# Low-part subtraction of z moved from the Vector engine to GpSimd, interleaved with the degree-diagonal loop

A Trainium2 kernel in raw Bass, reviewed for correctness before it was run.

## The reference

~~~python
import numpy as np
import jax
import jax.numpy as jnp
def _softmax(x, axis=-1):
    return jax.nn.softmax(x, axis=axis)
def _gelu(x):
    return jax.nn.gelu(x, approximate=True)
def _silu(x):
    return jax.nn.silu(x)
def _sigmoid(x):
    return jax.nn.sigmoid(x)
def _layernorm(x, axis=-1, eps=1e-5):
    m = jnp.mean(x, axis=axis, keepdims=True)
    v = jnp.var(x, axis=axis, keepdims=True)
    return (x - m) / jnp.sqrt(v + eps)
def _scatter_add(tgt, idx, src, axis=0):
    return tgt.at[idx].add(src)
def _segment_sum(src, seg, n):
    return jax.ops.segment_sum(src, seg, n)
kernel_name = 'mk_adj_preln_d1_adj_128_6d1711'
def setup_inputs(seed: int = 0):
    np.random.seed(seed)
    _w = jnp.asarray
    def _rec_inputs():
        import jax
        import jax.numpy as jnp
        _gk = jax.random.key(seed)
        x = -9.806e-05 + 1 * jax.random.normal(jax.random.fold_in(_gk, 1), (8192, 128), jnp.float32)
        _w = (1.0 + jnp.arange(8192, dtype=jnp.float32)) ** -0.5
        _w = _w / _w.mean()
        _pij = jnp.clip(0.000488281 * _w[:, None] * _w[None, :], 0.0, 1.0)
        _a = jax.random.uniform(jax.random.fold_in(_gk, 2), (8192, 8192)) < _pij
        _a = jnp.logical_or(_a, jnp.eye(8192, dtype=bool))
        _af = _a.astype(jnp.float32)
        _af = _af * jax.random.uniform(jax.random.fold_in(_gk, 3), (8192, 8192), jnp.float32, 0.05, 1)
        adj = _af
        return x, adj
    x, adj = _rec_inputs()
    def _L0_gnn_setup():
        import jax, jax.numpy as jnp
        import numpy as np
        def _lap_mul(A, x):
            d = 1.0 / jnp.sqrt(jnp.sum(A, axis=-1))
            return d[:, None] * (A @ (d[:, None] * x))
        key = jax.random.key(seed)
        k1, k2, k3, k4, k5, k6 = jax.random.split(key, 6)
        N, D_IN, D_OUT = (4096, 128, 128)
        x = jax.random.normal(k1, (N, D_IN), dtype=jnp.float32)
        A = jax.random.uniform(k2, (N, N), dtype=jnp.float32)
        s1 = 1.0 / np.sqrt(D_IN)
        W1 = jax.random.uniform(k3, (D_IN, D_OUT), minval=-s1, maxval=s1, dtype=jnp.float32)
        b1 = jax.random.uniform(k4, (D_OUT,), minval=-s1, maxval=s1, dtype=jnp.float32)
        W2 = jax.random.uniform(k5, (D_IN, D_OUT), minval=-s1, maxval=s1, dtype=jnp.float32)
        b2 = jax.random.uniform(k6, (D_OUT,), minval=-s1, maxval=s1, dtype=jnp.float32)
        return {'x': x, 'A': A, 'W1': W1, 'b1': b1, 'W2': W2, 'b2': b2, 'sigma': 1, 'k': 4}
    _L0_gnn_all = _L0_gnn_setup()
    _L0_gnn_in = {k: v for k, v in _L0_gnn_all.items() if k in ('W1', 'b1', 'W2', 'b2', )}
    del _L0_gnn_all
    return {
        "x": x,
        "adj": adj,
        "L0_gnn_W1": _L0_gnn_in["W1"],
        "L0_gnn_b1": _L0_gnn_in["b1"],
        "L0_gnn_W2": _L0_gnn_in["W2"],
        "L0_gnn_b2": _L0_gnn_in["b2"],
    }
def reference(x, adj, L0_gnn_W1, L0_gnn_b1, L0_gnn_W2, L0_gnn_b2):
    import jax
    import jax.numpy as jnp
    def _L0_gnn_ref(x, A, W1, b1, W2, b2, sigma, k):
        import jax, jax.numpy as jnp
        import numpy as np
        def _lap_mul(A, x):
            d = 1.0 / jnp.sqrt(jnp.sum(A, axis=-1))
            return d[:, None] * (A @ (d[:, None] * x))
        z = _lap_mul(A, x) @ W1 + b1
        z = jax.nn.leaky_relu(z, negative_slope=0.1)
        sq = jnp.sum(z * z, axis=-1)
        d2 = sq[:, None] + sq[None, :] - 2.0 * (z @ z.T)
        d2 = jnp.maximum(d2, 0.0)
        S = jnp.sqrt(d2 + 1e-10)
        S = jnp.exp(-S / (2.0 * sigma))
        order = jnp.argsort(-S, axis=-1)
        ranks = jnp.argsort(order, axis=-1)
        S = jnp.where(ranks < k, S, 0.0)
        A2 = S + A
        out = _lap_mul(A2, x) @ W2 + b2
        return out
    h = jnp.maximum(_layernorm(x, axis=-1), 0.0)
    x = x + _L0_gnn_ref(h, adj, L0_gnn_W1, L0_gnn_b1, L0_gnn_W2, L0_gnn_b2, 1, 4)
    return x
_drawn_inputs = setup_inputs
def setup_inputs(seed=0):
    import zlib
    import numpy as np
    out = dict(_drawn_inputs(seed))
    spreads = {}
    factors = {}
    for name, (base, spread) in spreads.items():
        noise = np.random.default_rng([zlib.crc32(name.encode()), seed]).standard_normal(out[name].shape)
        drawn = base * np.exp(spread * noise) if base else spread * noise
        out[name] = jnp.asarray(drawn.astype(out[name].dtype))
    for name, factor in factors.items():
        out[name] = (out[name] * factor).astype(out[name].dtype)
    return out
~~~

## The kernel before

This version passed the check below.

Parts that the change does not touch are left out, as marked.

~~~python
from contextlib import ExitStack
import concourse.bass as bass
import concourse.mybir as mybir
import numpy as np
P = 128
N = 8192
D = 128
TILES = N // P
SLAB = 512
SLABS = N // SLAB
QT = SLAB // P
QUADS = TILES // QT
GROUPS = 8
SPG = SLABS // GROUPS
QPG = QUADS // GROUPS
PREPS = 4
PREP_SLABS = PREPS
PREP_TILES = TILES // PREPS
BATCHES = QUADS // PREPS
PREP_FIRST = 2
PARTS = 4
PART_QUADS = QUADS // PARTS
PART_TILES = TILES // PARTS
RING = 4
BLOCK = QT * SLAB
HALVES = 2
HALF = BLOCK // HALVES
HIGHS = 4
TOPK = 4
PADT = 2
CHUNKS = (((4, False, True), (3, True, False), (4, False, True), (3, True, False), (2, False, False)),
          ((3, True, True), (4, False, True), (3, True, False), (4, False, False), (2, True, False)))
NCHUNKS = len(CHUNKS[0])
CLAMPS = 2
assert all(sum(c[0] for c in cs) == SLABS and sum(c[2] for c in cs) == CLAMPS for cs in CHUNKS)
EARLY = PART_TILES + 4
EARLY_SLABS = (TILES - EARLY) // QT
LAST_QUADS = QUADS - PART_QUADS
EPS_LN = 1e-5
EPS_DIST = 1e-10
SLOPE = 0.1
def build(nc, x, at_blocks, w1, b1, w2, b2, out, w_table, hw2_table, partials):
    f32, f32r, bf16, u32 = mybir.dt.float32, mybir.dt.float32r, mybir.dt.bfloat16, mybir.dt.uint32
    ALU = mybir.AluOpType
    ACT = mybir.ActivationFunctionType
    AX = mybir.AxisListType
    ds = bass.ds
    x_tiles = x.rearrange("(t p) d -> p t d", p=P)
    out_tiles = out.rearrange("(t p) d -> p t d", p=P)
    hw2_tiles = hw2_table.rearrange("(t p) d -> p t d", p=P)
    w_tiles = w_table.rearrange("(t p) d -> p t d", p=P)
    def known(g):
        return QPG * g
    def order1(g):
        n = known(g)
        at_pos = [QUADS - 2 * (n - i) + 1 if g == 1 else (i + 1) * QUADS // n - 1 for i in range(n)]
        others = iter(range(n, QUADS))
        return [(at_pos.index(pos), True) if pos in at_pos else (next(others), False) for pos in range(QUADS)]
    def mults_through(g, pos):
        return sum(mult for _, mult in order1(g)[:pos + 1])
    def mults_before(g):
        return sum(SPG * known(i) for i in range(g))
    MULTS1 = mults_before(GROUPS)
    READS1 = SLABS * QUADS
    blocks2 = [(slab, q) for slab in range(SLABS) for q in range(known(slab // SPG), QUADS)]
    start2 = [[b[0] for b in blocks2].index(slab) for slab in range(SLABS)] + [len(blocks2)]
    READS2 = len(blocks2)
    READS3 = SLABS * PART_QUADS
    assert READS1 % RING == 0 and READS2 % RING == 0 and PART_QUADS == RING == QT
    ADDS = QUADS - 1
    GATHERS = QT * TOPK
    CONSTANTS = 12
    ADD_CREDIT = RING
    MULT_CREDIT = RING
    HALF_CREDIT = HALVES * RING
    TURN = 1
    ctx = ExitStack()
    with ctx:
        def sb(name, shape, dt=f32):
            return ctx.enter_context(nc.sbuf_tensor(name, shape, dt))
        def sem(name):
            return ctx.enter_context(nc.semaphore(name))
        place = [-(-nc.sbuf_base // 32) * 32]
        def room(nbytes):
            place[0] += nbytes
            return place[0] - nbytes
        def at(offset, name, shape, dt=f32):
            return nc.alloc_sbuf_tensor_at(name, shape, dt, offset=offset)
        def sb(name, shape, dt=f32):
            size = int(np.prod(shape[1:])) * {f32: 4, f32r: 4, u32: 4, bf16: 2}[dt]
            return at(room(-(-size // 32) * 32), name, shape, dt)
        r1 = room(4 * (N + PADT * P))
        xu = at(r1, "xu", [P, N])
        z_hi = at(r1, "z_hi", [P, N + PADT * P], f32r)
        w_hi = at(r1, "w_hi", [P, TILES, D], f32r)
        r2 = room(4 * (N + PADT * P))
        acc = at(r2, "acc", [P, BLOCK])
        half = at(r2 + 8192, "half", [P, BLOCK // 2])
        colsum = at(r2 + 12288, "colsum", [P, SLAB])
        hs = at(r2 + 14336, "hs", [P, QT, D])
        hT = at(r2 + 16384, "hT", [P, QT * P])
        square = at(r2 + 18432, "square", [P, PREP_TILES, D])
        hw2_out = at(r2 + 18432, "hw2_out", [P, PREP_TILES, D])
        z_lo = at(r2, "z_lo", [P, N + PADT * P], f32r)
        w_lo = at(r2, "w_lo", [P, TILES, D], f32r)
        r3 = room(4 * N)
        hw1 = at(r3, "hw1", [P, TILES, D])
        y_lo = at(r3, "y_lo", [P, TILES, D], f32r)
        row0 = at(r3, "row0", [P, N])
        w_all = at(r3, "w_all", [P, TILES, D])
        r4 = room(4 * N)
        y_hi = at(r4, "y_hi", [P, TILES, D], f32r)
        row1 = at(r4, "row1", [P, N])
        gat = at(r4, "gat", [P, QT * TOPK * D])
        near = at(r4 + 8192, "near", [P, QT * D])
        oT = at(r4 + 10240, "oT", [P, SLAB])
        xs = at(r4 + 12288, "xs", [P, QT * D])
        mix = at(r4 + 14336, "mix", [P, QT * D])
        outs = at(r4 + 16384, "outs", [P, QT * D])
        part_in = at(r4 + 18432, "part_in", [P, SLAB])
        part_late = at(r4 + 20480, "part_late", [P, (SLABS - EARLY_SLABS) * SLAB])
        rows = [row0, row1]
        r5 = room(4 * RING * BLOCK)
        ring = at(r5, "ring", [P, RING, BLOCK])
        ring_lo = at(r5, "ring_lo", [P, RING, BLOCK], f32r)
        ra = room(4 * HIGHS * HALF)
        a_hi = at(ra, "a_hi", [P, HIGHS, HALF], f32r)
        w_first = at(ra, "w_first", [P, PART_TILES, D])
        part_out = at(ra + 8192, "part_out", [P, SLAB])
        nsq = sb("nsq", [P, N], bf16)
        r6 = room(6 * 4 * SLAB)
        diag = at(r6, "diag", [P, SLAB])
        d_row = at(r6 + 2048, "d_row", [P, SLAB])
        u_sum = at(r6 + 4096, "u_sum", [P, SLAB])
        z_slab = at(r6 + 6144, "z_slab", [P, SLAB])
        zsq = at(r6 + 8192, "zsq", [P, SLAB])
        rest = at(r6 + 10240, "rest", [P, SLAB])
# ... lines 138 to 144 left out
        top_i = [at(r6 + 6336 + 32 * u, f"top_i{u}", [P, 8], u32) for u in range(2)]
        sq_mid = sb("sq_mid", [P, SLAB], bf16)
        ident = sb("ident", [P, P])
        ones = sb("ones", [P, P])
        neg_ones = sb("neg_ones", [P, P])
        part_rows = sb("part_rows", [P, P], bf16)
        w12 = sb("w12", [P, 2, D])
        b1c = sb("b1c", [P, 1])
        b2row = sb("b2row", [P, D])
        b2all = sb("b2all", [P, D])
        eps_ln = sb("eps_ln", [P, 1])
        eps_dist = sb("eps_dist", [P, 1])
        mean = sb("mean", [P, PREP_TILES])
        var = sb("var", [P, PREP_TILES])
        std = sb("std", [P, PREP_TILES])
        rowsum = sb("rowsum", [P, TILES])
        root = sb("root", [P, TILES])
        newton = sb("newton", [P, TILES])
        inverse = sb("inverse", [P, TILES])
        deg = sb("deg", [P, TILES])
        deg2 = sb("deg2", [P, TILES])
        near_sum = sb("near_sum", [P, TILES])
        nsq_col = sb("nsq_col", [P, TILES])
        sq_col = sb("sq_col", [P, TILES])
        assert place[0] <= nc.sbuf_usable_end
        xn = xu[:, :].rearrange("p (t d) -> p t d", d=D)
        psum = ctx.enter_context(nc.psum_tensor("psum", [P, 8 * SLAB], f32))
        def bank(i, n=1):
            return psum[:, i * SLAB:(i + n) * SLAB]
        row_ps = bank(7)[:, 0:TILES]
        const_made = sem("const_made")
# ... lines 176 to 197 left out
        hw_saved = sem("hw_saved")
        hw2_stored = sem("hw2_stored")
        hw2_loaded = sem("hw2_loaded")
        folded = sem("folded")
# ... lines 202 to 216 left out
        zsq_made = sem("zsq_made")
        z_hi_made = sem("z_hi_made")
        z_made = sem("z_made")
        sq_ps = sem("sq_ps")
        sq_hi_made = sem("sq_hi_made")
# ... lines 222 to 258 left out
        def split2(k):
            return k, 16 * ((READS1 + k) // RING + 1), k % RING, k
        def early(slab, pos):
            return (slab * PART_QUADS + (READS2 + pos),
                    slab * (16 * PART_QUADS // RING) + 16 * ((READS1 + READS2 + pos) // RING + 1), pos % RING)
        def split3(slab, pos):
            return (slab * LAST_QUADS + (READS2 + READS3 + pos),
                    slab * (16 * LAST_QUADS // RING) + 16 * ((READS1 + READS2 + READS3 + pos) // RING + 1),
                    pos % RING, slab * LAST_QUADS + (READS2 + pos))
# ... lines 268 to 273 left out
        def each_tile(eng, tile):
            with eng.Fori(0, PART_TILES // 2 + 1) as pair:
                for u in range(2):
                    tile(lambda k, c=0, u=u: pair * (2 * k) + (u * k + c), u)
            for t in range(PART_TILES + 2, EARLY):
                tile(lambda k, c=0, t=t: t * k + c, t % 2, single=t)
            with eng.Fori(0, EARLY_SLABS) as slab:
                for q in range(QT):
                    tile(lambda k, c=0, q=q: slab * (QT * k) + ((EARLY + q) * k + c), q % 2, slab=slab, q=q)
        block = ctx.enter_context(nc.Block())
        @block.sync
        def _(sp):
# ... lines 286 to 293 left out
            for g in range(GROUPS):
                with sp.Fori(SPG * g, SPG * (g + 1)) as slab:
                    for pos in range(QUADS):
                        if pos < RING:
# ... lines 298 to 341 left out
            load_early(0)
            sp.wait_ge(hw2_stored, 16 * PREPS)
            sp.dma_start(w_first[:, :, :], hw2_tiles[:, 0:PART_TILES, :]).then_inc(hw2_loaded, 16)
            store_w(0)
            with sp.Fori(1, EARLY_SLABS + 1) as slab:
                load_early(slab)
                store_part(slab - 1)
            sp.wait_ge(row_free, 2 + TILES - 1)
            for part in range(1, PARTS):
# ... lines 351 to 353 left out
                sp.dma_start(w_all[:, t, :], hw2_tiles[:, t, :]).then_inc(hw2_loaded, 16)
            with sp.Fori(EARLY_SLABS + 2, SLABS - 1) as slab:
                load_early(slab)
            for part in range(1, PARTS):
                store_w(part)
            load_early(SLABS - 1)
            for pos in range(LAST_QUADS):
                reload(0, pos)
                if pos == RING:
                    sp.wait_ge(part_saved, SLABS + TURN)
                    sp.dma_start(partials[:, EARLY_SLABS * SLAB:], part_late[:, :]).then_inc(part_stored, 16)
            sp.wait_ge(part_stored, 16 * (EARLY_SLABS + 1 + TURN))
            load_part(0)
            for pos in range(LAST_QUADS):
                reload(1, pos)
                if pos == PART_QUADS:
                    load_x(0)
                if pos == PART_QUADS + 3:
                    sp.wait_ge(oT_ps, 1)
                    load_part(1)
            with sp.Fori(2, SLABS) as slab:
                for pos in range(LAST_QUADS):
                    reload(slab, pos)
                    if pos == PART_QUADS:
                        wait_alone(sp, outs_made, slab - 1)
                        store_out(slab - 2)
                    if pos == PART_QUADS + 2:
                        wait_alone(sp, out_stored, (slab - 1) * 16)
                        load_x(slab - 1)
                    if pos == PART_QUADS + 3:
                        wait_alone(sp, oT_ps, slab)
                        load_part(slab)
            sp.wait_ge(outs_made, SLABS - 1)
            store_out(SLABS - 2)
            sp.wait_ge(out_stored, 16 * (SLABS - 1))
            load_x(SLABS - 1)
            sp.wait_ge(outs_made, SLABS)
            store_out(SLABS - 1)
            sp.wait_ge(w_stored, 16 * PARTS)
            sp.wait_ge(out_stored, 16 * SLABS)
        @block.gpsimd
        def _(pool):
            nc.gpsimd.memset(b2row[:, :], 0.0).then_inc(row0_clear, 1)
            made = [0]
            def constant(ins):
                made[0] += 1
                ins.then_inc(const_made, 1)
                pool.wait_ge(const_made, made[0])
            constant(nc.gpsimd.memset(ident[:, :], 0.0))
            constant(nc.gpsimd.affine_select(out=ident[:, :], in_=ident[:, :], compare_op=ALU.not_equal, fill=1.0,
                                             base=0, pattern=[[-1, P]], channel_multiplier=1))
            constant(nc.gpsimd.memset(ones[:, :], 1.0))
            constant(nc.gpsimd.memset(neg_ones[:, :], -1.0))
            constant(nc.gpsimd.memset(eps_ln[:, :], EPS_LN))
            constant(nc.gpsimd.memset(eps_dist[:, :], EPS_DIST))
            constant(nc.gpsimd.memset(part_rows[:, :], 0.0))
            for r in (0, 32, 64):
                constant(nc.gpsimd.memset(part_rows[r:r + 1, :], 1.0))
            constant(nc.gpsimd.memset(z_hi[:, N:N + PADT * P].bitcast(f32), 0.0))
            constant(nc.gpsimd.memset(z_lo[:, N:N + PADT * P].bitcast(f32), 0.0))
            assert made[0] == CONSTANTS
            with pool.Fori(0, SLABS) as slab:
                wait_alone(pool, y_made, slab + 1)
                wait_alone(pool, d_row_ps, slab + TURN)
                nc.gpsimd.tensor_tensor(diag[:, :].rearrange("p (c i) -> p c i", c=QT),
                                        ident[:, :].unsqueeze(1).to_broadcast([P, QT, P]),
                                        deg[:, ds(slab * QT, QT)].unsqueeze(2).to_broadcast([P, QT, P]),
                                        ALU.mult).then_inc(diag_made, 1)
            pool.wait_ge(d_row_ps, SLABS + TURN)
            for u in range(2):
                for z2, z in ((z2_hi, z_hi), (z2_lo, z_lo)):
                    zt = z[:, u * P:(u + 1) * P].bitcast(f32)
                    nc.gpsimd.tensor_tensor(z2[:, u, :], zt, zt, ALU.add).then_inc(z2_made, 1)
            pool.wait_ge(sq_lo_made, SLABS)
            for u in range(2):
                nc.gpsimd.memset(top_v[u][:, :], 0.0).then_inc(tops_clear, 1)
                nc.gpsimd.memset(top_i[u][:, :], 0).then_inc(tops_clear, 1)
            pool.wait_ge(tops_clear, 4)
            def tile(at_tile, u, slab=None, q=None, single=None):
                wait_alone(pool, row_free, at_tile(1, 1))
                for kept, found in ((v_all, top_v), (i_all, top_i)):
                    nc.gpsimd.tensor_copy(kept[:, ds(at_tile(1), 1), :].rearrange("p a k -> p (a k)"),
                                          found[u][:, 0:TOPK]).then_inc(top_saved, 1)
                start = 0
                for i, (size, _, mine) in enumerate(CHUNKS[u]):
                    if mine:
                        wait_alone(pool, score_saved, at_tile(NCHUNKS, i + 1 + 2))
                        part = rows[u][:, start * SLAB:(start + size) * SLAB]
                        nc.gpsimd.tensor_scalar(part, part, 0.0, None, ALU.min).then_inc(clamped, 1)
                    start += size
                wait_alone(pool, score_ps, at_tile(NCHUNKS, NCHUNKS))
                for z2, z in ((z2_hi, z_hi), (z2_lo, z_lo)):
                    zt = z[:, ds(at_tile(P, 2 * P), P)].bitcast(f32)
                    nc.gpsimd.tensor_tensor(z2[:, u, :], zt, zt, ALU.add).then_inc(z2_made, 1)
            each_tile(pool, tile)
            for u in range(2):
                pool.wait_ge(row_free, TILES + 1 + u)
                nc.gpsimd.tensor_copy(v_all[:, TILES + u, :], top_v[u][:, 0:TOPK]).then_inc(top_saved, 1)
                nc.gpsimd.tensor_copy(i_all[:, TILES + u, :], top_i[u][:, 0:TOPK]).then_inc(top_saved, 1)
            pool.wait_ge(top_saved, 2 * (PADT + TILES))
            pool.wait_ge(w_stored, 16 * PARTS)
            def gathers(slab, first):
                if not first:
                    pool.wait_ge(gathered, slab * (16 * GATHERS))
                    wait_alone(pool, near_made, slab * QT)
                nc.gpsimd.tensor_copy(gather_i[:, :],
                                      i_all[:, ds(slab * QT + PADT, QT), :].rearrange("p a k -> p (a k)")
                                      ).then_inc(gather_i_made, 1)
                wait_alone(pool, gather_i_made, slab + 1)
                for c in range(GATHERS):
                    nc.gpsimd.indirect_dma_start(
                        gat[:, c * D:(c + 1) * D], None, w_table[:, :],
                        bass.IndirectOffsetOnAxis(ap=gather_i[:, c:c + 1], axis=0)).then_inc(gathered, 16)
            gathers(0, True)
            with pool.Fori(1, SLABS) as slab:
                gathers(slab, False)
        @block.scalar
        def _(act):
            act.sem_inc(d_row_made, TURN)
            act.sem_inc(part_saved, TURN)
            act.sem_inc(score_saved, 2)
            act.sem_inc(part_stored, 16 * TURN)
            act.wait_ge(const_made, CONSTANTS)
            act.wait_ge(b2_ps, 1)
            nc.scalar.activation(b2all[:, :], bank(4)[:, 0:D], ACT.Copy).then_inc(b2_made, 1)
# ... lines 479 to 492 left out
            def prepare(part):
# ... lines 494 to 509 left out
                act.dma_start(hw2_tiles[:, ds(part * PREP_TILES, PREP_TILES), :],
                              hw2_out[:, :, :]).then_inc(hw2_stored, 16)
            def sweep1(g, slab, first=False):
                prep = g * SPG < PREP_SLABS
                if not first:
                    root_of(slab - 1)
                if prep:
                    if not first:
                        wait_alone(act, hw2_stored, slab * 16)
                    normalise(slab)
                if first:
# ... lines 521 to 531 left out
            for g in range(GROUPS):
                with act.Fori(max(SPG * g, 1), SPG * (g + 1)) as slab:
                    sweep1(g, slab)
            def high_parts(this):
# ... lines 536 to 551 left out
            def z_parts(slab):
                wait_alone(act, z_slab_made, slab + 1)
                nc.scalar.activation(z_hi[:, ds(slab * SLAB, SLAB)], z_slab[:, :], ACT.Copy).then_inc(z_hi_made, 1)
                nc.scalar.activation(zsq[:, :], z_slab[:, :], ACT.Square).then_inc(zsq_made, 1)
            for k in range(READS2 + 4):
                if k < READS2:
                    high_parts(split2(k))
                if k - 3 in start2[1:]:
                    split_squares(start2.index(k - 3) - 1)
                if k == 1:
                    root_of(SLABS - 1)
                if k == 4:
                    y_high(SLABS - 1)
                if k - 1 in start2:
                    slab = start2.index(k - 1)
                    if slab:
                        z_parts(slab - 1)
# ... lines 569 to 643 left out
            last_pass(1, 1)
            with act.Fori(1, SLABS // 2) as pair:
                for odd in range(2):
                    last_pass(pair * 2 + odd, odd)
            out_to_sbuf(SLABS - 1, 1)
        @block.vector
        def _(dve):
# ... lines 651 to 680 left out
            LT = PREP_TILES
            for g in range(GROUPS):
                prep = g * SPG < PREP_SLABS
                def sweep1(slab, first=False):
                    if prep:
# ... lines 686 to 691 left out
                        nc.vector.tensor_tensor(xq, xq, mean[:, :].unsqueeze(2).to_broadcast([P, LT, D]),
                                                ALU.subtract).then_inc(centred, 1)
                    arrived1(dve, slab, 0)
                    arrived1(dve, slab, 1)
                    dve.wait_ge(folded, slab * 2 + TURN)
                    nc.vector.tensor_tensor(acc[:, :], ring[:, 0, :], ring[:, 1, :], ALU.add).then_inc(added, 1)
                    for pos in range(2, QUADS):
                        arrived1(dve, slab, pos)
                        dve.wait_ge(added, slab * ADDS + (ADD_CREDIT + pos - 1))
                        nc.vector.tensor_tensor(acc[:, :], acc[:, :], ring[:, pos % RING, :],
                                                ALU.add).then_inc(added, 1)
                        if prep and pos == 3:
                            dve.wait_ge(squared, slab + 1)
                            nc.vector.tensor_reduce(var[:, :], square[:, :, :], AX.X, ALU.add).then_inc(var_made, 1)
                        if pos == 4 and not first:
                            degrees(slab - 1)
                        if prep and pos == 6:
                            dve.wait_ge(std_made, slab + 1)
                            nc.vector.reciprocal(var[:, :], std[:, :]).then_inc(ln_step, 1)
                            dve.wait_ge(ln_step, slab * 3 + 3)
                            nc.vector.tensor_tensor(xq, xq, var[:, :].unsqueeze(2).to_broadcast([P, LT, D]),
                                                    ALU.mult).then_inc(normed, 1)
                    dve.wait_ge(added, slab * ADDS + (ADD_CREDIT + ADDS))
                    nc.vector.tensor_tensor(half[:, :], acc[:, 0:BLOCK // 2], acc[:, BLOCK // 2:BLOCK],
                                            ALU.add).then_inc(folded, 1)
                    dve.wait_ge(folded, slab * 2 + (1 + TURN))
                    dve.wait_ge(rowsum_ps, slab + TURN)
                    nc.vector.tensor_tensor(colsum[:, :], half[:, 0:SLAB], half[:, SLAB:2 * SLAB],
                                            ALU.add).then_inc(folded, 1)
                if g == 0:
                    sweep1(0, True)
                with dve.Fori(max(SPG * g, 1), SPG * (g + 1)) as slab:
                    sweep1(slab)
            def low_parts(this):
                for hf in range(HALVES):
                    here = slice(hf * HALF, (hf + 1) * HALF)
                    dve.wait_ge(hi_made, this[3] * HALVES + (hf + 1))
                    nc.vector.tensor_tensor(ring_lo[:, this[2], here], ring[:, this[2], here],
                                            a_hi[:, (HALVES * this[2] + hf) % HIGHS, :].bitcast(f32),
                                            ALU.subtract).then_inc(lo_made, 1)
            def split_squares(slab):
                if slab:
                    dve.wait_ge(sq_lo_made, slab)
                dve.wait_ge(sq_hi_made, slab + 1)
                nc.vector.tensor_tensor(rest[:, :], bank(5), nsq[:, ds(slab * SLAB, SLAB)],
                                        ALU.subtract).then_inc(sq_rest, 1)
                dve.wait_ge(sq_mid_made, slab + 1)
                dve.wait_ge(sq_rest, slab + (1 + TURN))
                nc.vector.tensor_tensor(nsq[64:96, ds(slab * SLAB, SLAB)], rest[64:96, :], sq_mid[64:96, :],
                                        ALU.subtract).then_inc(sq_lo_made, 1)
            def z_of(slab):
                up = bank(slab % 4)
                dve.wait_ge(d_row_made, slab + (1 + TURN))
                products_done(dve, start2[slab + 1])
                if slab:
                    dve.wait_ge(zsq_made, slab)
                if slab >= SPG:
                    nc.vector.tensor_tensor(u_sum[:, :], up, xu[:, ds(slab * SLAB, SLAB)],
                                            ALU.add).then_inc(u_step, 1)
                    dve.wait_ge(u_step, slab - (SPG - 1))
                    nc.vector.tensor_tensor(u_sum[:, :], u_sum[:, :], d_row[:, :], ALU.mult).then_inc(z_scaled, 1)
                else:
                    nc.vector.tensor_tensor(u_sum[:, :], up, d_row[:, :], ALU.mult).then_inc(z_scaled, 1)
                dve.wait_ge(z_scaled, slab + 1)
                nc.vector.tensor_scalar(u_sum[:, :], u_sum[:, :], b1c[:, 0:1], None, ALU.add).then_inc(z_shifted, 1)
                dve.wait_ge(z_shifted, slab + 1)
                nc.vector.scalar_tensor_tensor(z_slab[:, :], u_sum[:, :], SLOPE, u_sum[:, :], ALU.mult,
                                               ALU.max).then_inc(z_slab_made, 1)
            def z_low(slab):
                dve.wait_ge(z_hi_made, slab + 1)
                nc.vector.tensor_tensor(z_lo[:, ds(slab * SLAB, SLAB)], z_slab[:, :],
                                        z_hi[:, ds(slab * SLAB, SLAB)].bitcast(f32),
                                        ALU.subtract).then_inc(z_made, 1)
            dve.wait_ge(partial_saved, SLABS - SPG)
            dve.wait_ge(hw2_stored, 16 * PREPS)
            for k in range(READS2 + 4):
                if k < QUADS:
                    dve.wait_ge(y_hi_made, k + 1)
                    t = slice(k * QT, (k + 1) * QT)
                    nc.vector.tensor_tensor(y_lo[:, t, :], hw1[:, t, :], y_hi[:, t, :].bitcast(f32),
                                            ALU.subtract).then_inc(y_lo_made, 1)
                if k < READS2:
                    low_parts(split2(k))
                if k == 2:
                    degrees(SLABS - 1)
                    nc.vector.tensor_copy(rowsum[:, :], row_ps).then_inc(rowsum_saved, 1)
                if k - 3 in start2[1:]:
                    split_squares(start2.index(k - 3) - 1)
                if k in start2[1:]:
                    z_of(start2.index(k) - 1)
                if k - 1 in start2[1:]:
                    z_low(start2.index(k - 1) - 1)
            dve.wait_ge(sq_lo_made, SLABS)
            dve.wait_ge(tops_clear, 4)
            dve.sem_inc(row_free, 2)
            def degrees2(t):
                dve.wait_ge(root2_made, 1 + (t.start > 0))
                inverse_root(deg2[:, t], rowsum[:, t], root[:, t], newton[:, t])
            def sums2(t):
                dve.wait_ge(kern_made, 1 + (t.start > 0))
                step(nc.vector.tensor_reduce(near_sum[:, t], kern[:, t, :], AX.X, ALU.add))
                nc.vector.tensor_tensor(rowsum[:, t], rowsum[:, t], near_sum[:, t], ALU.add).then_inc(sum2_made, 1)
                dve.wait_ge(sum2_made, 1 + (t.start > 0))
            def tile(at_tile, u, slab=None, q=None, single=None):
                if single == PART_TILES + 2:
                    dve.wait_ge(rowsum_saved, 1)
                    sums2(slice(0, PART_TILES))
                if single == PART_TILES + 3:
                    degrees2(slice(0, PART_TILES))
                    dve.wait_ge(hw2_loaded, 16)
                    scale_w(0)
                dve.wait_ge(negated, at_tile(NCHUNKS - CLAMPS, NCHUNKS - CLAMPS))
                wait_alone(dve, clamped, at_tile(CLAMPS, CLAMPS))
                nc.vector.max(top_v[u][:, :], rows[u][:, :]).then_inc(max_found, 1)
                wait_alone(dve, max_found, at_tile(1, 1))
                nc.vector.max_index(top_i[u][:, :], top_v[u][:, :], rows[u][:, :]).then_inc(row_free, 1)
            def scale_w(part):
                t = slice(part * PART_TILES, (part + 1) * PART_TILES)
                w = w_all[:, t, :] if part else w_first[:, :, :]
                nc.vector.tensor_tensor(w, w, deg2[:, t].unsqueeze(2).to_broadcast([P, PART_TILES, D]),
                                        ALU.mult).then_inc(w_made, 1)
            def low_w(part):
                t = slice(part * PART_TILES, (part + 1) * PART_TILES)
                dve.wait_ge(w_hi_made, part)
                nc.vector.tensor_tensor(w_lo[:, t, :], w_all[:, t, :], w_hi[:, t, :].bitcast(f32),
                                        ALU.subtract).then_inc(w_lo_made, 1)
            each_tile(dve, tile)
            sums2(slice(PART_TILES, TILES))
            degrees2(slice(PART_TILES, TILES))
            dve.wait_ge(hw2_loaded, 16 * PARTS)
            for part in range(1, PARTS):
                scale_w(part)
                if part > 1:
                    low_w(part - 1)
            low_w(PARTS - 1)
            def neighbour(slab, c):
                if c == 0:
                    dve.wait_ge(gathered, slab * (16 * GATHERS) + 16 * GATHERS)
                rows_c = gat[:, c * TOPK * D:(c + 1) * TOPK * D]
                g3 = rows_c.rearrange("p (k d) -> p k d", d=D)
                weights = kern[:, ds(slab * QT + c, 1), :].rearrange("p t k -> p (t k)")
                nc.vector.tensor_tensor(g3, g3, weights.unsqueeze(2).to_broadcast([P, TOPK, D]),
                                        ALU.mult).then_inc(near_step, 1)
                wait_alone(dve, near_step, slab * QT + (c + 1))
                nc.vector.tensor_reduce(near[:, c * D:(c + 1) * D], rows_c.rearrange("p (k d) -> p d k", d=D),
                                        AX.X, ALU.add).then_inc(near_made, 1)
            def output(slab, stage):
                m3 = mix[:, :].rearrange("p (c d) -> p c d", d=D)
# ... lines 840 to 864 left out
            last_pass(1)
            with dve.Fori(1, SLABS // 2) as pair:
                for odd in range(2):
                    last_pass(pair * 2 + odd)
# ... lines 869 to 873 left out
        def _(pe):
# ... lines 875 to 897 left out
            for g in range(GROUPS):
                if g > 2:
                    pe.wait_ge(partial_saved, SPG * (g - 2))
                with pe.Fori(SPG * g, SPG * (g + 1)) as slab:
                    batches = range(BATCHES if g * SPG < PREP_SLABS else 0)
                    first_batches = batches[:PREP_FIRST] if g else batches
# ... lines 904 to 943 left out
            for k in range(READS2 + 2):
# ... lines 945 to 956 left out
                if k - 1 in start2[1:]:
                    squares(start2.index(k - 1) - 1)
            def early_product(dst, slab, q):
                this = early(slab, q)
# ... lines 961 to 965 left out
            def tile(at_tile, u, slab=None, q=None, single=None):
                pe.wait_ge(z2_made, at_tile(2, 2))
                start = 0
                for i, (size, upper, _) in enumerate(CHUNKS[u]):
                    if u == 0 and i == 1:
                        pe.wait_ge(sq_lo_made, SLABS)
                        pe.wait_ge(z_made, SLABS)
                    if i == NCHUNKS - 1 and slab is not None:
                        if q == 0:
# ... lines 975 to 979 left out
                    for c, j in enumerate(cols):
                        nc.tensor.matmul(bank(4 * upper + c), z2_hi[:, u, :], z_hi[:, j], start=True, stop=False)
                        nc.tensor.matmul(bank(4 * upper + c), z2_hi[:, u, :], z_lo[:, j], start=False, stop=False)
                    for c, j in enumerate(cols):
                        nc.tensor.matmul(bank(4 * upper + c), z2_lo[:, u, :], z_hi[:, j], start=False, stop=False)
                    for c, j in enumerate(cols):
                        ins = nc.tensor.matmul(bank(4 * upper + c), part_rows[:, :],
# ... lines 987 to 989 left out
            pe.wait_ge(z_scaled, SLABS)
            pe.wait_ge(z_made, CHUNKS[0][0][0])
            each_tile(pe, tile)
            pe.wait_ge(part_saved, EARLY_SLABS + TURN)
            for q in range(PART_QUADS):
                early_product(bank(7), EARLY_SLABS, q)
            pe.wait_ge(score_saved, 2 + TILES * NCHUNKS)
            with pe.Fori(EARLY_SLABS + 1, SLABS) as slab:
                for q in range(PART_QUADS):
                    early_product(psum[:, ds(slab * -SLAB + (EARLY_SLABS + 7) * SLAB, SLAB)], slab, q)
# ... lines 1000 to 1018 left out
            last_pass(1, 1, True)
            with pe.Fori(1, SLABS // 2) as pair:
                for odd in range(2):
                    last_pass(pair * 2 + odd, odd)
            transposes(SLABS - 1)
def kernel(x, adj, L0_gnn_W1, L0_gnn_b1, L0_gnn_W2, L0_gnn_b2):
    import concourse.bacc as bacc
    from concourse.bass_utils import run_bass_kernel_spmd
    at = np.asarray(adj).T.reshape(QUADS, QT, P, SLABS, SLAB)
# ... lines 1028 to 1033 left out
    nc = bacc.Bacc("TRN2", target_bir_lowering=False, num_devices=1, dynamic_dma_scratch_size=8192)
    f32 = mybir.dt.float32
    aps = {k: nc.dram_tensor(k, list(a.shape), f32, kind="ExternalInput").ap() for k, a in arrays.items()}
    out = nc.dram_tensor("out", [N, D], f32, kind="ExternalOutput").ap()
    w_table = nc.dram_tensor("w_table", [N, D], f32, kind="Internal").ap()
    partials = nc.dram_tensor("partials", [P, N], f32, kind="Internal").ap()
    hw2_table = nc.dram_tensor("hw2_table", [N, D], f32, kind="Internal").ap()
    build(nc, **aps, out=out, w_table=w_table, hw2_table=hw2_table, partials=partials)
    r = run_bass_kernel_spmd(nc, [arrays], core_ids=[0])
    return r.results[0]["out"]
~~~

## The change

The second pass keeps the Vector engine busy with block low parts, so the change moves the subtraction `z_lo = z_slab - z_hi` to GpSimd, which is mostly idle there. GpSimd builds the next slab's diagonal first and then finishes the previous slab's low part. `z_of` gains a wait on `z_made`, so that `z_slab` is not overwritten before GpSimd has read it. A dead first definition of `sb` is also dropped.

~~~diff
--- before.py
+++ after.py
@@ -75,10 +75,8 @@
     HALF_CREDIT = HALVES * RING
     TURN = 1
     ctx = ExitStack()
     with ctx:
-        def sb(name, shape, dt=f32):
-            return ctx.enter_context(nc.sbuf_tensor(name, shape, dt))
         def sem(name):
             return ctx.enter_context(nc.semaphore(name))
         place = [-(-nc.sbuf_base // 32) * 32]
         def room(nbytes):
@@ -411,15 +409,26 @@
                 constant(nc.gpsimd.memset(part_rows[r:r + 1, :], 1.0))
             constant(nc.gpsimd.memset(z_hi[:, N:N + PADT * P].bitcast(f32), 0.0))
             constant(nc.gpsimd.memset(z_lo[:, N:N + PADT * P].bitcast(f32), 0.0))
             assert made[0] == CONSTANTS
-            with pool.Fori(0, SLABS) as slab:
+            def diagonals(slab):
                 wait_alone(pool, y_made, slab + 1)
                 wait_alone(pool, d_row_ps, slab + TURN)
                 nc.gpsimd.tensor_tensor(diag[:, :].rearrange("p (c i) -> p c i", c=QT),
                                         ident[:, :].unsqueeze(1).to_broadcast([P, QT, P]),
                                         deg[:, ds(slab * QT, QT)].unsqueeze(2).to_broadcast([P, QT, P]),
                                         ALU.mult).then_inc(diag_made, 1)
+            def z_low(slab):
+                wait_alone(pool, z_hi_made, slab + 1)
+                nc.gpsimd.tensor_tensor(z_lo[:, ds(slab * SLAB, SLAB)], z_slab[:, :],
+                                        z_hi[:, ds(slab * SLAB, SLAB)].bitcast(f32),
+                                        ALU.subtract).then_inc(z_made, 1)
+            diagonals(0)
+            pool.wait_ge(hw2_stored, 16 * PREPS)
+            with pool.Fori(1, SLABS) as slab:
+                diagonals(slab)
+                z_low(slab - 1)
+            z_low(SLABS - 1)
             pool.wait_ge(d_row_ps, SLABS + TURN)
             for u in range(2):
                 for z2, z in ((z2_hi, z_hi), (z2_lo, z_lo)):
                     zt = z[:, u * P:(u + 1) * P].bitcast(f32)
@@ -744,8 +753,9 @@
                 dve.wait_ge(d_row_made, slab + (1 + TURN))
                 products_done(dve, start2[slab + 1])
                 if slab:
                     dve.wait_ge(zsq_made, slab)
+                    dve.wait_ge(z_made, slab)
                 if slab >= SPG:
                     nc.vector.tensor_tensor(u_sum[:, :], up, xu[:, ds(slab * SLAB, SLAB)],
                                             ALU.add).then_inc(u_step, 1)
                     dve.wait_ge(u_step, slab - (SPG - 1))
@@ -756,13 +766,8 @@
                 nc.vector.tensor_scalar(u_sum[:, :], u_sum[:, :], b1c[:, 0:1], None, ALU.add).then_inc(z_shifted, 1)
                 dve.wait_ge(z_shifted, slab + 1)
                 nc.vector.scalar_tensor_tensor(z_slab[:, :], u_sum[:, :], SLOPE, u_sum[:, :], ALU.mult,
                                                ALU.max).then_inc(z_slab_made, 1)
-            def z_low(slab):
-                dve.wait_ge(z_hi_made, slab + 1)
-                nc.vector.tensor_tensor(z_lo[:, ds(slab * SLAB, SLAB)], z_slab[:, :],
-                                        z_hi[:, ds(slab * SLAB, SLAB)].bitcast(f32),
-                                        ALU.subtract).then_inc(z_made, 1)
             dve.wait_ge(partial_saved, SLABS - SPG)
             dve.wait_ge(hw2_stored, 16 * PREPS)
             for k in range(READS2 + 4):
                 if k < QUADS:
@@ -778,10 +783,8 @@
                 if k - 3 in start2[1:]:
                     split_squares(start2.index(k - 3) - 1)
                 if k in start2[1:]:
                     z_of(start2.index(k) - 1)
-                if k - 1 in start2[1:]:
-                    z_low(start2.index(k - 1) - 1)
             dve.wait_ge(sq_lo_made, SLABS)
             dve.wait_ge(tops_clear, 4)
             dve.sem_inc(row_free, 2)
             def degrees2(t):
~~~

## The check

The check is the build for the chip, then a run in the instruction-level simulator with its race detector on. The run must end, and the outputs must be finite and agree with the reference within bounds. The ways it can end:

A. it passes
B. a data race: two accesses to the same memory (SBUF, PSUM or DRAM) that nothing orders, a PSUM bank conflict among them
C. a semaphore race: a wait that different increments can meet, or an increment or clear that is not ordered with a wait and can change what the wait sees
D. deadlock or hang: instructions wait on each other for ever, whether the build finds the cycle, the simulator stops, or the run times out
E. NaN or inf turns up in an output or on the way
F. wrong values: finite, but they differ from the reference by more than the check allows
G. a read of memory that was never written or still holds another tile's data, or an access out of bounds
H. the build refuses the kernel: no space, an operand or instruction that the hardware rules do not allow, or a check of the builder such as low-precision accumulation
I. the chip stops the program with an error

## The review, before the run

**`z_slab`, reuse from slab to slab.** The Vector engine writes it and ACT reads it (`z_hi`, `zsq`). GpSimd now reads it too. `z_of(slab)` waits for `zsq_made >= slab` and the new `dve.wait_ge(z_made, slab)`, so the readers of slab-1 have finished. Safe for slabs 1 to 15.

**`z_lo` over the old contents of r2** (`acc`, `half`, `colsum`, `hs`, `hT`, `square`, `hw2_out`). `z_low(0)` waits for `z_hi_made >= 1`. That follows ACT's read of the `z_slab` written in `z_of(0)` at k=16, after `degrees(SLABS - 1)` at k=2. The DMA reads of `hw2_out` are covered by `pool.wait_ge(hw2_stored, 16 * PREPS)`. Safe.

**`z_lo` readers.**
- PE waits for `z_made >= 4` before the first chunk and `z_made >= SLABS` before the second. Only GpSimd increments it, 16 times (15 in the loop and one after).
- GpSimd's first `z2` additions read columns 0 to 255, written by `z_low(0)`. That write is observed through `z_made` 1, `z_of(1)`, `z_hi_made` 2 and the wait in `z_low(1)`.
- Later `z2` reads follow `score_ps`, and PE had waited for all 16.

**Deadlock.** GpSimd runs `diagonals(s)` and then `z_low(s-1)`, so `diagonals(s+1)` now sits behind `z_hi` of slab s-1.
- `start2` is 0, 16, 32, 46, …, 140, 142, 144.
- In the tightest place, `z_of(14)` at k=142 needs `z_low(13)`. That needs `diagonals(14)` (`d_row` of slab 13, already used) and `z_parts(13)` on ACT at k=141.
- `z_parts(13)` needs `z_of(13)` at k=140, which needs only products below 140. No cycle.
- The hidden PE position of the d_row product matters. The single `d_row` buffer already ties it to the previous slab's progress.

**Counts and builder.** `diag_made` still receives 16 increments. `(slab - 1) * SLAB` starts at 0 and ends at column 7679 in the loop; the last call covers the final 512. GpSimd already writes the `z2` matmul operands from `z_hi` and `z_lo` data, and no PSUM operand is involved. The first `sb` was shadowed before any use. Numerics are the same subtraction in fp32.

**Least trusted: the end of GpSimd's new sequence.** `top_i` starts at `r6 + 6336`, inside `z_slab` (`r6 + 6144` to `r6 + 8192`). After `z_low(SLABS - 1)` reads all of `z_slab`, GpSimd goes on to `nc.gpsimd.memset(top_i[u][:, :], 0)`.
- Before the change the reader was on the Vector engine. `pool.wait_ge(sq_lo_made, SLABS)` covered it, because `split_squares(15)` at k=147 came after `z_low(15)` at k=145 in that engine's order.
- Now the reader is on GpSimd, and its completion is `z_made` = 16.
- `sq_lo_made` 16 comes from `split_squares(15)`, whose chain runs through `zsq`, PE and ACT. The Vector engine has only waited for `z_made >= 15`.
- `d_row_ps` does not depend on it either, and GpSimd does not wait on the `z2_made` increments in between.
- So no semaphore that GpSimd observes shows that the read finished before the memsets write those bytes. Only program order separates them.

Elsewhere the kernel guards hazards within one engine. `dve.wait_ge(sq_lo_made, slab)` protects `rest` between a Vector read and a later Vector write. On the chip each Q7 core works on its own 16 partitions, and the long wait makes real damage unlikely. The open question is whether the race detector accepts program order for a read followed by a write on one engine. A `pool.wait_ge(z_made, SLABS)` before the `top_v` and `top_i` memsets would close it.

A 0.43, B 0.46, C 0.02, D 0.04, E 0.01, F 0.01, G 0.01, H 0.015, I 0.005.

Forecast: B

## The result

The version failed with a data race.

~~~text
RaceCondition: Single-core race (core 0)
WRITE(top_v0_93) without proper synchronization with prior op READ(z_slab_84) which is Pool instruction #50, but this WRITE is only synchronized with Pool instructions through #49.
Prior Instruction I-2454 :  PL TensorTensor out=[dt.float32r@z_lo_59_set+7680:[[8448, 128], [1, 512]]] in=[dt.float32@z_slab_84_set:[[512, 128], [1, 512]], dt.float32@z_hi_50_set+7680:[[8448, 128], [1, 512]]] op=AluOpType.subtract  update:S[z_made]++1
Current Instruction I-2461 :  PL Memset wait:S[sq_lo_made]>=16 out=[dt.float32@top_v0_93_set:[[8, 128], [1, 8]]] mode=Const constant=0  update:S[tops_clear]++1
~~~

## The repair

A later version passed the same check. Against the failing version:

~~~diff
--- before.py
+++ after.py
@@ -423,18 +423,19 @@
                                         z_hi[:, ds(slab * SLAB, SLAB)].bitcast(f32),
                                         ALU.subtract).then_inc(z_made, 1)
             diagonals(0)
             pool.wait_ge(hw2_stored, 16 * PREPS)
             with pool.Fori(1, SLABS) as slab:
                 diagonals(slab)
                 z_low(slab - 1)
             z_low(SLABS - 1)
             pool.wait_ge(d_row_ps, SLABS + TURN)
+            pool.wait_ge(z_made, SLABS)
             for u in range(2):
                 for z2, z in ((z2_hi, z_hi), (z2_lo, z_lo)):
                     zt = z[:, u * P:(u + 1) * P].bitcast(f32)
                     nc.gpsimd.tensor_tensor(z2[:, u, :], zt, zt, ALU.add).then_inc(z2_made, 1)
             pool.wait_ge(sq_lo_made, SLABS)
             for u in range(2):
                 nc.gpsimd.memset(top_v[u][:, :], 0.0).then_inc(tops_clear, 1)
                 nc.gpsimd.memset(top_i[u][:, :], 0).then_inc(tops_clear, 1)
             pool.wait_ge(tops_clear, 4)
~~~

## Why

The fault is a write over memory that an earlier instruction of the same engine reads, with no wait that proves the read complete. The reader is the call after the new loop, `z_low(SLABS - 1)`. The writer is `nc.gpsimd.memset(top_v[u][:, :], 0.0)`.

**Which trip.** The prior instruction in the message writes `z_lo` at +7680. That is 15 * 512, so it is the subtraction for slab 15, after the loop. It reads all 512 columns of `z_slab`, which lies at `r6 + 6144`. The placement of `top_v` is among the lines left out, but the message pairs a write of `top_v0` with a read of `z_slab`, so they share bytes. The printed offset of `top_i`, `r6 + 6336`, lies in the same buffer.

**Why only the last slab.** For slabs 0 to 14 the completion of the read comes back to GpSimd by a chain. `z_low(s)` increments `z_made`, and `z_of(s+1)` passes the added `dve.wait_ge(z_made, slab)` and makes `z_slab`. ACT then increments `z_hi_made`, and GpSimd waits for that in `z_low(s+1)`. There is no `z_of(16)`, so nothing closes this chain for slab 15. That agrees with the message: the write is synchronized "through #49", and the read is #50.

**What stands between the two.** GpSimd waits for `d_row_ps`, issues four `z2` additions and waits for `sq_lo_made >= 16`. The last of these comes from `split_squares(15)` on the Vector engine. That engine's highest wait on `z_made` is 15, in `z_of(15)`. The message shows that wait on the memset (`wait:S[sq_lo_made]>=16`) and finds that it does not cover the read.

**Why the earlier version passed.** There the last `z_low` ran on the Vector engine at k = 145, two steps before `split_squares(15)` at k = 147. The semaphore that GpSimd waited for was therefore incremented by a later instruction of the reader's own engine. Moving the reader to GpSimd broke this link. The wait stayed but no longer said anything about the read.

**The repair.** It is one line, `pool.wait_ge(z_made, SLABS)`. Only GpSimd increments `z_made`: 15 times in the loop and once after it. The value 16 therefore means that every one of those subtractions has completed. The wait stands before the memsets in GpSimd's order, so both `top_v` and `top_i` are written after the last read of `z_slab`.

This is a real completion wait, so it establishes the missing order and does not merely silence the checker. It cannot hang on itself, since the sixteenth increment comes from an instruction earlier in the same queue. The later version passed the same check.

The wait also stands before the `z2` additions, which read `z_lo` columns 0 to 255. Those came from `z_low(0)`, which the chain above had already ordered. No other line of the version was altered. The removed first `sb` and the added `dve.wait_ge(z_made, slab)` did not cause the reported race; the latter correctly guards the Vector engine's overwrites.

**Not settled.** The run reported one pair. The `top_i` memsets overlap `z_slab` by their printed offsets and had the same missing wait, but no message for them is shown. A wait placed just before the memsets should serve as well; this is not run.

## On a chip

Damage on the chip looks unlikely, and no chip run is shown. The Trainium skill's "GPSIMD Engine Reference" says that consecutive GpSimd instructions are no barrier between the eight cores, but that each core works through its own 16 partitions of every instruction in turn. Here the memset of a partition falls to the core that read that partition, with four additions and a wait in between, so the failure shown is the checker's finding of a missing completion wait.

## The review in hindsight

The forecast was right and the place was named. The deciding step compared the reader's old and new engines: "Now the reader is on GpSimd, and its completion is `z_made` = 16", together with the count that the Vector engine waits only up to 15. The wait it proposed is the line in the repair, which stands before the `z2` additions as well as before the memsets.

It worked from the offset of `top_i`, while the run reported `top_v0`, which is cleared first and whose offset is left out.

It left A almost level with B because it did not decide whether program order on one engine satisfies the detector. The code it quoted, `dve.wait_ge(sq_lo_made, slab)`, already guards exactly this case: a Vector read of `rest` followed by a later Vector write. GpSimd's own `constant` helper, which waits after each instruction, points the same way. These passages justified more weight on B.

## What to carry to other kernels

When an operation moves to another engine, list the buffers it reads and find who writes each of them next, including differently named buffers at the same address. A wait that covered the old reader through its engine's own later increments may say nothing about the new one. Check the last trip separately: a chain that returns through the next trip does not exist for it. Program order on GpSimd did not satisfy this race detector even for a read followed by a write, so wait on the reader's own semaphore.
